# A change to a kernel

A Trainium2 kernel in raw Bass for eight cores. Each change is traced through the code before it is run; then its result is given, and at the end why.

## The inputs

From the reference program:

~~~python
kernel_name = 'mk_prb_d1_jaxref_2048_a8fe0f'
def setup_inputs(seed: int = 0):
    np.random.seed(seed)
    _w = jnp.asarray
    def _L0_attn_setup():
        import jax, jax.numpy as jnp
        import numpy as np
        D_MODEL = 2048
        N_HEADS = 16
        D_K = D_MODEL // N_HEADS
        EPS = 1e-06
        key = jax.random.key(seed)
        ks = jax.random.split(key, 9)
        s = 1.0 / np.sqrt(D_MODEL)
        return {'x': jax.random.normal(ks[0], (4, 4096, D_MODEL), dtype=jnp.float32), 'Wq': jax.random.normal(ks[1], (D_MODEL, D_MODEL), dtype=jnp.float32) * s, 'bq': jnp.zeros((D_MODEL,), dtype=jnp.float32), 'Wk': jax.random.normal(ks[2], (D_MODEL, D_MODEL), dtype=jnp.float32) * s, 'bk': jnp.zeros((D_MODEL,), dtype=jnp.float32), 'Wv': jax.random.normal(ks[3], (D_MODEL, D_MODEL), dtype=jnp.float32) * s, 'bv': jnp.zeros((D_MODEL,), dtype=jnp.float32), 'Wo': jax.random.normal(ks[4], (D_MODEL, D_MODEL), dtype=jnp.float32) * s, 'bo': jnp.zeros((D_MODEL,), dtype=jnp.float32)}
    _L0_attn_in = _L0_attn_setup()
    def _L0_ffn_setup():
        import jax, jax.numpy as jnp
        import numpy as np
        HIDDEN = 2048
        INTER = 5504
        LUT_SIZE = 16
        def _ghost_linear(x, idx, lut):
            w = lut[idx]
            return jnp.einsum('bsh,oh->bso', x, w)
        key = jax.random.key(seed)
        k_x, k_lut, k_g, k_u, k_d = jax.random.split(key, 5)
        x = jax.random.normal(k_x, (2, 4096, HIDDEN), dtype=jnp.float32)
        lut = jax.random.normal(k_lut, (LUT_SIZE,), dtype=jnp.float32) * 0.02
        gate_idx = jax.random.randint(k_g, (INTER, HIDDEN), 0, LUT_SIZE, dtype=jnp.int32)
        up_idx = jax.random.randint(k_u, (INTER, HIDDEN), 0, LUT_SIZE, dtype=jnp.int32)
        down_idx = jax.random.randint(k_d, (HIDDEN, INTER), 0, LUT_SIZE, dtype=jnp.int32)
        return {'x': x, 'lut': lut, 'gate_idx': gate_idx, 'up_idx': up_idx, 'down_idx': down_idx}
    _L0_ffn_in = _L0_ffn_setup()
    _d = {
        "L0_attn_x": _L0_attn_in["x"],
        "L0_attn_Wq": _L0_attn_in["Wq"],
        "L0_attn_bq": _L0_attn_in["bq"],
        "L0_attn_Wk": _L0_attn_in["Wk"],
        "L0_attn_bk": _L0_attn_in["bk"],
        "L0_attn_Wv": _L0_attn_in["Wv"],
        "L0_attn_bv": _L0_attn_in["bv"],
        "L0_attn_Wo": _L0_attn_in["Wo"],
        "L0_attn_bo": _L0_attn_in["bo"],
        "L0_ffn_lut": _L0_ffn_in["lut"],
        "L0_ffn_gate_idx": _L0_ffn_in["gate_idx"],
        "L0_ffn_up_idx": _L0_ffn_in["up_idx"],
        "L0_ffn_down_idx": _L0_ffn_in["down_idx"],
    }
    _x0 = _d["L0_attn_x"]
    _d["L0_attn_x"] = jax.random.normal(jax.random.fold_in(jax.random.key(seed), 1), (2, 4096, 2048), dtype=_x0.dtype)
    del _x0
    return _d
~~~

## The kernel

This version passes the check below. Parts that the changes do not touch are left out, as marked.

~~~python
import contextlib
import numpy as np
import ml_dtypes
import concourse.bass as bass
import concourse.mybir as mybir
from concourse.bass_utils import run_bass_kernel_spmd
F32 = mybir.dt.float32
BF16 = mybir.dt.bfloat16
I8 = mybir.dt.int8
I32 = mybir.dt.int32
U16 = mybir.dt.uint16
U8 = mybir.dt.uint8
AF = mybir.ActivationFunctionType
ALU = mybir.AluOpType
D = 2048
H = 16
S = 4096
T = 1024
NT = 32
OT = 8
FT = 6
DC = 16
IC = 43
NG = 2 * IC
NK = 3 * IC
NU = 4 * NT
NS = 3
WCH = 16
NW3 = 6
NVF = 6
LN_EPS = 1e-5
Z_EPS = 1e-6
def unit(u):
    if u < 4 * FT:
        return u % FT, u // FT
    return u // 4, u % 4
def first_unit(t):
    return t if t < FT else 4 * t
def vec_pairs(k):
    if k < 56:
        return 0 if k % 8 in (0, 3, 6) else 1
    if k < 64:
        return 1
    if k < 96:
        return 2 if k % 4 == 3 else 1
    return 1 if k % 4 == 3 else 2
def act_planes(k):
    return 8 - vec_pairs(k)
def ring_no(k, i):
    return 7 * k + (i - 1, i, i if i < VEC2 else i + 1)[vec_pairs(k)]
def min_needs(k, m):
    return PL0[k] + (m + 2, m + 1, m + 1 if m < VEC2 else m)[vec_pairs(k)]
# ... lines 53 to 56 left out
PL_ALL = PL0[NK]
# ... lines 58 to 60 left out
def planes_by_unit():
    out, n = [], 2
    for u in range(NU):
        if u >= 5:
            n += 2 if u < 7 else (4 if u % 5 == 0 else 3)
        out.append(n)
    return out
KW = 8
PL_A = planes_by_unit()
PL_Q = [PL_A[-1] + 13 * (g + 1) // 8 for g in range(2 * H)]
KS = 0
while PL0[KS + 2] <= PL_Q[-1]:
    KS += 2
PL_G = [PL_Q[-1] + 6 * (ic + 1) + (ic + 1) // 8 for ic in range(IC)]
PL_D = [PL_G[-1] + 43 + 46 * q for q in range(4)]
NCH = WCH + IC
NEV = NCH - 8 - (WCH - 1) + 1
def tile_at(planes):
    return max(k for k in range(NK + 1) if PL0[k] <= planes)
PRE_K = [tile_at(PL_G[-1]) + d for d in (2, 9, 16, 23)]
KA = tile_at(PL_A[NU - 7]) + 2
KF = tile_at(PL_Q[20])
KACT = tile_at(PL_G[IC - 4])
def gi_sync(k):
    return k < KW + 2 or KA <= k < KS + 2
def gi_act(k):
    return k >= KACT
def gi_count(k):
    return sum(1 for i in range(k % 2, k + 1, 2) if gi_sync(i) == gi_sync(k) and gi_act(i) == gi_act(k))
OIC = 4
def build():
    nc = bass.Bass("TRN2", target_bir_lowering=False, dynamic_dma_scratch_size=4096)
    xb = nc.dram_tensor("xb", [S, D], F32, kind="ExternalInput").ap()
    wk = nc.dram_tensor("wk", [4, 128, DC * 512], F32, kind="ExternalInput").ap()
    wv = nc.dram_tensor("wv", [4, 128, DC * 512], F32, kind="ExternalInput").ap()
    wq = nc.dram_tensor("wq", [4, 128, DC * 512], F32, kind="ExternalInput").ap()
    wo = nc.dram_tensor("wo", [4, 128, WCH * 512], F32, kind="ExternalInput").ap()
    bk = nc.dram_tensor("bk", [1, D], F32, kind="ExternalInput").ap()
    bv = nc.dram_tensor("bv", [128, D], F32, kind="ExternalInput").ap()
    xt = nc.dram_tensor("xt", [NT - FT, 128, D], F32, kind="ExternalInput").ap()
    bq = nc.dram_tensor("bq", [128, H], F32, kind="ExternalInput").ap()
    bo = nc.dram_tensor("bo", [128, D], F32, kind="ExternalInput").ap()
    gidx = nc.dram_tensor("gidx", [NK, 128, 2 * D], I8, kind="ExternalInput").ap()
    lut16 = nc.dram_tensor("lut16", [1, 16], F32, kind="ExternalInput").ap()
    dkc = nc.dram_tensor("dkc", [128, NT], F32, kind="ExternalInput").ap()
    epr = nc.dram_tensor("epr", [1, T], F32, kind="ExternalInput").ap()
    eye_in = nc.dram_tensor("eye_in", [128, 128], BF16, kind="ExternalInput").ap()
    y = nc.dram_tensor("y", [T, D], F32, kind="ExternalOutput").ap()
    wh = nc.dram_tensor("wh", [NK, 128, D], BF16, kind="Internal").ap()
    mrow = nc.dram_tensor("mrow", [NT - FT, 256], F32, kind="Internal").ap()
    rd = nc.dram_tensor("rd", [H, T], F32, kind="Internal").ap()
    es = contextlib.ExitStack()
    with es:
        def sb(stack, name, shape, dt):
            return stack.enter_context(nc.sbuf_tensor(name, shape, dt))
        def ps(name, shape, dt):
            return es.enter_context(nc.psum_tensor(name, shape, dt))
        def sem(name):
            return es.enter_context(nc.semaphore(name))
# ... lines 120 to 158 left out
        wk_bf = sb(esA, "wk_bf", [128, 4, DC, 512], BF16)
# ... lines 160 to 175 left out
        kfirst = sb(esS, "kfirst", [128, 8, 512], BF16)
# ... lines 177 to 188 left out
        QT = sb(esQ, "QT", [128, H, T], BF16)
# ... lines 190 to 219 left out
        xo = [sb(esD, f"xo{i}", [128, 512], F32) for i in range(4)] + xoB
        esD.close()
        wos = [wo_s0, wo_s1, wo_s2]
        kvb = [ps(f"kvb{i}", [128, 512], F32) for i in range(5)]
        pp = [ps(f"pp{i}", [128, 512], F32) for i in range(2)]
        with nc.psum_tensor("ps_t", [128, 8, 128], BF16) as ps_t:
# ... lines 226 to 234 left out
        dbank = [kvb[4], pp[0], pp[1], ps_o, kvb[0], kvb[1], kvb[2], kvb[3]]
# ... lines 236 to 272 left out
        s_k = sem("s_k")
        s_v = sem("s_v")
        s_kv = sem("s_kv")
        s_ke = sem("s_ke")
        s_ve = sem("s_ve")
# ... lines 278 to 306 left out
        s_ye = sem("s_ye")
        s_y = [sem(f"s_y{i}") for i in range(8)]
        def x_slot(t):
            return t % 4
        def x_round(t):
            return t // 4 + 1
        def xn_slot(t):
            return t % 3
        def xT(t, dc):
            if t < OT:
                return xown[:, dc, t * 128 : (t + 1) * 128]
            return xmid[t % 2][:, dc, :]
        def xT_half(t, g):
            return xown[:, g * 8 : (g + 1) * 8, t * 128 : (t + 1) * 128]
        def gi_sem(k):
            return (s_gia if gi_act(k) else s_gis if gi_sync(k) else s_gi)[k % 2]
        def dec_idx(eng, k):
            if k >= 2:
                eng.wait_ge(s_pl, PL0[k - 1])
                if vec_pairs(k - 2):
                    eng.wait_ge(s_mn, 7 * (k - 2) + (1, 1, VEC2 + 1)[vec_pairs(k - 2)])
            eng.dma_start(out=gi[k % 2][:], in_=gidx[k, :, :]).then_inc(gi_sem(k), 16)
        def dec_out(eng, k):
            eng.wait_ge(s_mn, 7 * (k + 1))
            eng.dma_start(out=wh[k, :, :], in_=wdec[k % 2][:].bitcast(BF16)).then_inc((s_whs if k < KS else s_wh)[k % 2], 16)
        def wh_done(eng, k):
            if k < KS:
                eng.wait_ge(s_whs[k % 2], 16 * (k // 2 + 1))
            else:
                eng.wait_ge(s_wh[k % 2], 16 * ((k - KS) // 2 + 1))
        rsc = []
        act_at = [0, 0]
        def dec_act(scalar, upto):
            while PL0[act_at[0]] + act_at[1] < min(upto, PL_ALL):
                k, i = act_at
                if i == 0:
                    scalar.wait_ge(s_e, k + 1)
                if i == 0 and vec_pairs(k) == 0:
                    if k >= 2:
                        wh_done(scalar, k - 2)
                    out = wdec[k % 2]
                else:
                    n = ring_no(k, i)
                    if n >= NS:
                        scalar.wait_ge(s_mn, n - NS + 1)
                    out = pln[n % NS]
                p = i if vec_pairs(k) else (i + 7) % 8
                scalar.activation(out[:], gi[k % 2][:].bitcast(BF16), AF.Abs, bias=bi8[:, p : p + 1],
                                  scale=rsc[p]).then_inc(s_pl, 1)
                if i == 0 and k + 1 < NK and gi_act(k + 1):
                    dec_idx(scalar, k + 1)
                act_at[1] += 1
                if act_at[1] == act_planes(k):
                    act_at[0], act_at[1] = k + 1, 0
        def dec_code(vector, k):
            w32 = gi[k % 2][:].bitcast(I32)
            vector.wait_ge(gi_sem(k), 16 * gi_count(k))
            vector.tensor_scalar(w32, w32, 0x0E010E01, 0x30003000, ALU.bitwise_and,
                                 ALU.bitwise_or).then_inc(s_e, 1)
        def pair_no(k):
            return 2 * PAIR0[k]
        def pair_xor(vector, k, i, w):
            vector.tensor_scalar(w[:].bitcast(I32), gi[k % 2][:].bitcast(I32), swi[:, i : i + 1], None,
                                 ALU.bitwise_xor).then_inc(s_pr, 1)
        def pair_pick(vector, i, w):
            vector.tensor_scalar(w[:], w[:], hi[:, i : i + 1], lo[:, i : i + 1], ALU.mult,
                                 ALU.max).then_inc(s_pr, 1)
        dve_at = [0]
        def dec_dve(vector, upto):
            while dve_at[0] < 7 * NK:
                k, m = divmod(dve_at[0], 7)
                need = min_needs(k, m)
                if need > upto:
                    return
                v, nxt = vec_pairs(k), vec_pairs(k + 1) if k + 1 < NK else 0
                w2 = pln[(7 * k + VEC2) % NS]
                if not (v == 2 and m == VEC2):
                    vector.wait_ge(s_pl, need)
                if m == 0:
                    if v:
                        vector.wait_ge(s_pr, pair_no(k) + 2)
                elif m in (1, 3) or (m == 2 and v < 2):
                    vector.drain()
                else:
                    vector.wait_ge(s_mn, 7 * k + m)
                vector.tensor_tensor(wdec[k % 2][:], wdec[k % 2][:], pln[(7 * k + m) % NS][:],
                                     ALU.min).then_inc(s_mn, 1)
                if v == 2 and m == 1:
                    vector.wait_ge(s_mn, 7 * k + 1)
                    pair_xor(vector, k, 6, w2)
                elif v == 2 and m == 2:
                    vector.wait_ge(s_pr, pair_no(k) + 3)
                    pair_pick(vector, 6, w2)
                elif m == 3 and k + 1 < NK:
                    dec_code(vector, k + 1)
                elif m == 4 and nxt:
                    vector.wait_ge(s_e, k + 2)
                    if k >= 1:
                        wh_done(vector, k - 1)
                    pair_xor(vector, k + 1, 7, wdec[(k + 1) % 2])
                elif m == 5 and nxt:
                    vector.wait_ge(s_pr, pair_no(k + 1) + 1)
                    pair_pick(vector, 7, wdec[(k + 1) % 2])
                dve_at[0] += 1
        def ln_root(scalar, t):
            scalar.wait_ge(s_var, t + 1)
            scalar.activation(sdev[:], mv[:, 1:2], AF.Sqrt, bias=lneps[:, 0:1]).then_inc(s_sq, 1)
        def ln_stats(vector, t):
            x_t = xts[x_slot(t)]
            vector.wait_ge(s_x[x_slot(t)], 16 * x_round(t))
            for c in range(4):
                vector.bn_stats(st6[:, c, :], x_t[:, c * 512 : (c + 1) * 512])
            vector.drain()
            vector.bn_aggr(mv[:], st6[:])
            vector.drain().then_inc(s_var, 1)
        def ln_scale(vector, t):
            vector.wait_ge(s_sq, t + 1)
            if t >= 2:
                vector.wait_ge(s_n1, t - 1)
            r = rstd[:, t % 2 : t % 2 + 1]
            vector.reciprocal(r, sdev[:])
            vector.drain()
            vector.scalar_tensor_tensor(nbias[:, t % 2 : t % 2 + 1], mv[:, 0:1], -1.0, r,
                                        ALU.mult, ALU.mult).then_inc(s_rs, 1)
        def ln_norm_lead(vector, t):
            x_t, xn = xts[x_slot(t)], xns[xn_slot(t)]
            if t >= 3:
                vector.wait_ge(s_t, 2 * (t - 2))
            vector.tensor_scalar(xn[:, 0:1024], x_t[:, 0:1024], mv[:, 0:1], rstd[:, t % 2 : t % 2 + 1],
                                 ALU.subtract, ALU.mult).then_inc(s_n0, 1)
        def ln_norm_act(scalar, t):
            x_t, xn = xts[x_slot(t)], xns[xn_slot(t)]
            scalar.wait_ge(s_rs, t + 1)
            if t >= 3:
                scalar.wait_ge(s_t, 2 * (t - 2))
            scalar.activation(xn[:, 1024:2048], x_t[:, 1024:2048], AF.Identity,
                              bias=nbias[:, t % 2 : t % 2 + 1],
                              scale=rstd[:, t % 2 : t % 2 + 1]).then_inc(s_n1, 1)
        def own_evict_a(scalar, t):
            scalar.wait_ge(s_t, 2 * t + 1)
            scalar.copy(xT_half(t, 0), ps_t[:]).then_inc(s_xa, 1)
        def own_evict_b(vector, t):
            vector.wait_ge(s_t, 2 * t + 2)
            vector.tensor_copy(xT_half(t, 1), ps_u).then_inc(s_xb, 1)
        def bias_mm(tensor, j):
            tensor.matmul(kfirst_bank[j][:], ones_r[:], bk_rowb[:, j * 512 : (j + 1) * 512],
                          start=True, stop=True).then_inc(s_bp, 1)
        def bias_evict(scalar, j):
            scalar.wait_ge(s_bp, j + 1)
            scalar.copy(bk_bf[:, j * 512 : (j + 1) * 512], kfirst_bank[j][:]).then_inc(s_be, 1)
        def own_pe(tensor, t):
            xn = xns[xn_slot(t)]
            for g in range(2):
                tensor.wait_ge(s_n1 if g else s_n0, t + 1)
                if t:
                    tensor.wait_ge(s_xb if g else s_xa, t)
                for c in range(8):
                    dc = g * 8 + c
                    i = tensor.transpose((ps_u if g else ps_t)[:, c, :],
                                         xn[:, dc * 128 : (dc + 1) * 128], eye_sb[:])
                i.then_inc(s_t, 1)
        def mid_load_half(sync, p, g):
            if p == FT and g == 0:
                sync.wait_ge(s_t, 2 * 4)
            else:
                sync.wait_ge(s_hs, 2 * (p - FT) + g)
            sync.dma_start(out=xh[:], in_=xb[p * 128 : (p + 1) * 128,
                                             g * 1024 : (g + 1) * 1024]).then_inc(s_xh, 16)
        def mid_load_xt(sync, p):
            if p == FT:
                sync.wait_ge(s_n0, 5)
                sync.wait_ge(s_n1, 5)
            else:
                sync.wait_ge(s_xc, p - FT)
            sync.dma_start(out=xtf[:], in_=xt[p - FT, :, :]).then_inc(s_xt, 16)
        def mid_row_out(sync, p):
            if p < OT:
                sync.wait_ge(s_ms, p - FT + 1)
            else:
                sync.wait_ge(s_var, p + 1)
            if p > FT:
                sync.wait_ge(s_md, 16 * (p - FT))
            if p < OT:
                sync.dma_start(out=mrw[:], in_=ms[:]).then_inc(s_mo, 16)
            else:
                sync.dma_start(out=mrw[:, 0:128], in_=mv[:, 0:1]).then_inc(s_mo, 16)
        def mid_row_put(sync, p):
            n = 256 if p < OT else 128
            sync.wait_ge(s_mo, 16 * (p - FT + 1))
            sync.dma_start(out=mrow[p - FT : p - FT + 1, 0:n], in_=mrw[:, 0:n]).then_inc(s_md, 16)
        def mid_row_in(sync, p):
            n = 256 if p < OT else 128
            sync.wait_ge(s_md, 16 * (p - FT + 1))
            sync.dma_start(out=mb[:, 0:n],
                           in_=mrow[p - FT : p - FT + 1, 0:n].to_broadcast([128, n])).then_inc(s_mb, 16)
        def mid_stats(vector, p, g):
            vector.wait_ge(s_xh, 16 * (2 * (p - FT) + g + 1))
            vector.bn_stats(st6[:, 2 * g, :], xh[:, 0:512])
            vector.bn_stats(st6[:, 2 * g + 1, :], xh[:, 512:1024]).then_inc(s_hs, 1)
            if g == 1:
                vector.drain()
                vector.bn_aggr(mv[:], st6[:])
                vector.drain().then_inc(s_var, 1)
        def mid_scale(vector, p):
# ... lines 511 to 517 left out
            if p >= OT + 2:
                vector.wait_ge(s_ve, first_unit(p - 1))
            vector.reciprocal(r, sdev[:])
            vector.drain()
# ... lines 522 to 538 left out
        def k_bank(u):
            if u < FT:
                return kfirst_bank[u]
            if u < FT + 3:
                return (ps_o, pp[0], kvb[4])[u - FT]
            return kvbank[(2 * (u - FT) - 4) % 3]
        def v_bank(u):
            if u < FT:
                return vfirst_bank[u]
            if u < FT + 3:
                return (pp[1], ps_o, pp[0])[u - FT]
            return kvbank[(2 * (u - FT) - 3) % 3]
        def k_buf(u):
            if u == FT + 2:
                return kfirst[:, 0, :]
            return kfirst[:, u, :] if u < FT else kbuf[u % 2][:]
        def v_buf(u):
            if u == FT + 2:
                return vfirst[:, 0, :, :]
            return vfirst[:, u, :, :] if u < FT else vbuf[u % 2][:]
        def k_first(tensor, u, c):
            if c == 0:
# ... lines 561 to 564 left out
                elif u == 5:
                    tensor.wait_ge(s_ke, 5)
                tensor.wait_ge(s_xa, u + 1)
            elif c == 2:
                tensor.wait_ge(s_xb, u + 1)
            if u == 0:
                tensor.wait_ge(s_wk0[c], 16)
            for dc in range(4 * c, 4 * c + 4):
                i = tensor.matmul(k_bank(u)[:], xT(u, dc), wk_bf[:, 0, dc, :],
                                  start=(dc == 0), stop=(dc == DC - 1))
            if c == 3:
                i.then_inc(s_k, 1)
        def v_first(tensor, u, c):
            if c == 0:
                if u < 3:
                    tensor.wait_ge(s_ke, u + 1)
                elif u == 4:
                    tensor.wait_ge(s_ke, 4)
                elif u == 5:
                    tensor.wait_ge(s_ve, 1)
            if u == 0:
                tensor.wait_ge(s_wv0[c], 16)
            for dc in range(4 * c, 4 * c + 4):
                i = tensor.matmul(v_bank(u)[:], xT(u, dc), wv_bf[:, 0, dc, :],
                                  start=(dc == 0), stop=(dc == DC - 1))
            if c == 3:
                i.then_inc(s_v, 1)
        def k_mm(tensor, u):
            t, j = unit(u)
            if u == FT + 2:
                tensor.wait_ge(s_xb, FT)
            elif u == FT + 3:
                tensor.wait_ge(s_ve, u - 2)
            elif u > FT + 3:
                tensor.wait_ge(s_ve, u - 1)
            if t >= FT and j == 0:
                tensor.wait_ge(s_xc, t - FT + 1)
            if t == 0 and j > 0:
                tensor.wait_ge(s_wk[j], 64)
            kb = k_bank(u)
            for dc in range(DC):
                i = tensor.matmul(kb[:], xT(t, dc), wk_bf[:, j, dc, :],
                                  start=(dc == 0), stop=(dc == DC - 1))
            i.then_inc(s_k, 1)
        def v_mm(tensor, u):
            t, j = unit(u)
            if t == 0 and j > 1:
                tensor.wait_ge(s_wv[j], 64)
            if FT < u < FT + 3:
                tensor.wait_ge(s_ke, u)
            elif u == FT + 3:
                tensor.wait_ge(s_ve, u - 1)
            elif u > FT + 3:
                tensor.wait_ge(s_ke, u)
            vp = v_bank(u)
            for dc in range(DC):
                if u == FT and dc % 4 == 0:
                    tensor.wait_ge(s_wv1[dc // 4], 16)
                i = tensor.matmul(vp[:], xT(t, dc), wv_bf[:, j, dc, :],
                                  start=(dc == 0), stop=(dc == DC - 1))
            i.then_inc(s_v, 1)
        def buf_free(eng, u):
            if u == FT + 2:
                eng.wait_ge(s_kv, 1)
            elif u > FT + 2:
                eng.wait_ge(s_kv, u - 1)
        def k_evict(vector, u):
            t, j = unit(u)
            kd, vd = k_buf(u), v_buf(u)
            vector.wait_ge(s_k, u + 1)
            buf_free(vector, u)
            if t < OT:
                vector.tensor_tensor(kd, k_bank(u)[:], bk_bf[:, j * 512 : (j + 1) * 512], ALU.add)
            else:
                vector.scalar_tensor_tensor(kd, k_bank(u)[:], mrs[:, t % 2 : t % 2 + 1],
                                            bk_bf[:, j * 512 : (j + 1) * 512], ALU.mult, ALU.add)
            if u < 4 * FT or j < 2:
                vector.tensor_copy(vd[:, :, 128], dk_sb[:, t : t + 1].to_broadcast([128, 4]))
            vector.drain()
            vector.tensor_scalar(kd, kd, 0.0, None, ALU.max).then_inc(s_ke, 1)
        def v_evict(scalar, u):
            scalar.wait_ge(s_v, u + 1)
            buf_free(scalar, u)
            if u == 0:
                scalar.wait_ge(s_dk, 16)
            t = unit(u)[0]
            sc = dk_sb[:, t : t + 1] if t < OT else mvs[:, t % 2 : t % 2 + 1]
            scalar.activation(v_buf(u)[:, :, 0:128], v_bank(u)[:].rearrange("p (a b) -> p a b", a=4),
                              AF.Copy, scale=sc).then_inc(s_ve, 1)
        def kv_mm(tensor, u):
            t, j = unit(u)
            kb, vb = k_buf(u), v_buf(u)
            tensor.wait_ge(s_ke, max(u + 1, FT))
            tensor.wait_ge(s_ve, max(u + 1, 4))
            for h4 in range(4):
                h = 4 * j + h4
                st, sp = t == 0 and h in (0, 3, 6, 9, 12), t == NT - 1
                lhs = kb[:, h4 * 128 : (h4 + 1) * 128]
                if h < 15:
                    i = tensor.matmul(kvb[h // 3][:, (h % 3) * 129 : (h % 3) * 129 + 129], lhs,
                                      vb[:, h4, :], start=st, stop=sp, skip_group_check=True)
                else:
                    tensor.matmul(kvb[0][:, 387:512], lhs, vb[:, h4, 0:125],
                                  start=st, stop=sp, skip_group_check=True)
                    i = tensor.matmul(kvb[1][:, 387:391], lhs, vb[:, h4, 125:129],
                                      start=st, stop=sp, skip_group_check=True)
            i.then_inc(s_kv, 1)
        def kv_evict(vector, h):
            vector.scalar_tensor_tensor(
                KV_sb[:, h, 0:128], bv_sb[:, h * 128 : (h + 1) * 128], ksum[:, h : h + 1],
                kvb[h // 3][:, (h % 3) * 129 : (h % 3) * 129 + 128], ALU.mult, ALU.add)
        def kv_evict_last(vector):
            vector.scalar_tensor_tensor(KV_sb[:, 15, 0:125], bv_sb[:, 1920:2045], ksum[:, 15:16],
                                        kvb[0][:, 387:512], ALU.mult, ALU.add)
            vector.scalar_tensor_tensor(KV_sb[:, 15, 125:128], bv_sb[:, 2045:2048], ksum[:, 15:16],
                                        kvb[1][:, 387:390], ALU.mult, ALU.add)
            vector.memset(ksx[:], 0.0)
            vector.drain()
            vector.tensor_copy(ksx[:].rearrange("p (j i) c -> p j (i c)", j=4)[:, :, 0:100:33],
                               ksum[:].rearrange("p (j i) -> p j i", j=4))
        def keep_busy(tensor, n):
            for _ in range(n):
                tensor.matmul(kvb[1][:, 0:128], eye_sb[:], eye_sb[:], start=True, stop=True)
        def z_mm(tensor):
            for h2 in range(2):
                for i in range(4):
                    for j in range(4):
                        h = 4 * j + i
                        mm = tensor.matmul(obank[h2][32 * j : 32 * j + 32, :], ksx[:, h, :],
                                           QT[:, h, h2 * 512 : (h2 + 1) * 512],
                                           start=(i == 0), stop=(i == 3))
                mm.then_inc(s_z, 1)
        def z_inv(vector):
            vector.wait_ge(s_ep, 16)
            for h2 in range(2):
                vector.wait_ge(s_z, h2 + 1)
                vector.tensor_tensor(rz[:, h2 * 512 : (h2 + 1) * 512], obank[h2][:],
                                     rz[:, h2 * 512 : (h2 + 1) * 512], ALU.add)
            vector.drain()
            vector.reciprocal(rz[:], rz[:]).then_inc(s_rz, 1)
        def rz_out(sync):
            sync.wait_ge(s_rz, 1)
            for j in range(4):
                sync.dma_start(out=rd[4 * j : 4 * j + 4, :], in_=rz[32 * j : 32 * j + 4, :]).then_inc(s_rd, 16)
        def rb_in(sync, h):
            if h == 0:
                sync.wait_ge(s_rd, 64)
            elif h >= 2:
                sync.wait_ge(s_oe, 2 * h - 2)
            sync.dma_start(out=rb[h % 2][:], in_=rd[h : h + 1, :].to_broadcast([128, T])).then_inc(s_rb[h % 2], 16)
        def o_mm(tensor, g):
            h, h2 = divmod(g, 2)
            if g < 2:
                tensor.wait_ge(s_rz, 1)
            else:
                tensor.wait_ge(s_oe, g - 1)
            tensor.matmul(obank[h2][:], KV_sb[:, h, :], QT[:, h, h2 * 512 : (h2 + 1) * 512],
                          start=True, stop=True).then_inc(s_ot, 1)
        def o_norm(vector, g):
            h, h2 = divmod(g, 2)
            vector.wait_ge(s_ot, g + 1)
            vector.wait_ge(s_rb[h % 2], 16 * (h // 2 + 1))
            vector.tensor_tensor(OTs[:, h, h2 * 512 : (h2 + 1) * 512], obank[h2][:],
                                 rb[h % 2][:, h2 * 512 : (h2 + 1) * 512], ALU.mult).then_inc(s_oe, 1)
        def wo_free(n):
            return NEV * (n // 2) + 1 + n % 2
        def w3_wait(eng, n):
            q, ic = divmod(4 * n + 3, IC)
            if ic < IC - 8:
                eng.wait_ge(s_ch, NEV * q + ic + 3)
            else:
                eng.wait_ge(s_d, 8 * (q + 1))
        with nc.Block() as blk:
            @blk.sync
            def _(sync):
# ... lines 740 to 760 left out
                for u in range(4, NU):
# ... lines 762 to 775 left out
                    if u == 124:
                        sync.wait_ge(s_xc, NT - FT)
                        sync.dma_start(out=bv_sb[:], in_=bv).then_inc(s_bv, 16)
                    while PL0[kd + 1] <= PL_A[u]:
# ... lines 780 to 783 left out
                    for p in range(FT, OT + 1):
                        if u == 4 * p - 10:
                            mid_load_half(sync, p, 0)
                        elif u == 4 * p - 7 and p < OT:
                            mid_load_half(sync, p, 1)
                            mid_load_xt(sync, p)
                        elif u == 4 * p - 5 and p < OT:
                            mid_row_out(sync, p)
                            mid_row_put(sync, p)
# ... lines 793 to 803 left out
                for k in range(3, NG):
# ... lines 805 to 813 left out
                    elif k == 9:
                        rb_in(sync, 0)
                    elif k % 4 == 3 and 1 <= (k - 7) // 4 < H:
                        rb_in(sync, (k - 7) // 4)
                n3 = 0
                for q in range(4):
# ... lines 820 to 822 left out
                    for t in range(8):
                        if q > 0:
                            sync.wait_ge(s_y[t], 16 * q)
                        sync.dma_start(out=xo[t][:],
                                       in_=xb[t * 128 : (t + 1) * 128,
                                              q * 512 : (q + 1) * 512]).then_inc(s_xo[t], 16)
                    last = IC - 2 if q == 3 else NW3 + (q * IC + IC - 8 - 4) // 4
                    while n3 < last:
                        if n3 >= NW3:
                            w3_wait(sync, n3 - NW3)
                        k = NG + n3
                        wh_done(sync, k)
                        sync.dma_start(out=w3r[n3 % NW3][:],
                                       in_=wh[k, :, :]).then_inc(s_w3[n3 % NW3], 16)
                        n3 += 1
                    for t in range(8):
                        sync.wait_ge(s_ye, 8 * q + t + 1)
                        sync.dma_start(out=y[t * 128 : (t + 1) * 128, q * 512 : (q + 1) * 512],
                                       in_=xo[t][:]).then_inc(s_y[t], 16)
                for t in range(8):
                    sync.wait_ge(s_y[t], 16 * 4)
            @blk.gpsimd
            def _(gpsimd):
                gpsimd.memset(ones_r[:], 1.0)
                gpsimd.memset(lneps[:], LN_EPS)
                for i in range(8):
                    gpsimd.memset(ebase[:, i : i + 1], float(2.0 ** (38 - 4 * i)))
                gpsimd.drain().then_inc(s_cst, 1)
                gpsimd.wait_ge(s_lut, 16)
                for c in range(4):
                    gpsimd.dma_start(out=wk_bf[:, 0, 4 * c : 4 * c + 4, :],
                                     in_=wk[0, :, c * 2048 : (c + 1) * 2048]).then_inc(s_wk0[c], 16)
                for c in range(4):
                    gpsimd.dma_start(out=wv_bf[:, 0, 4 * c : 4 * c + 4, :],
                                     in_=wv[0, :, c * 2048 : (c + 1) * 2048]).then_inc(s_wv0[c], 16)
                for j in range(1, 4):
# ... lines 859 to 863 left out
                    else:
                        gpsimd.wait_ge(s_kv, FT + 3)
                    for c in range(4):
                        gpsimd.dma_start(out=wk_bf[:, j, 4 * c : 4 * c + 4, :],
# ... lines 868 to 873 left out
                kd = KW
                for u in range(8, NU):
                    if u >= 124:
                        j = u - 124
                        gpsimd.wait_ge(s_k, u + 1)
                        for c in range(4):
                            gpsimd.dma_start(out=wq_bf[:, j, 4 * c : 4 * c + 4, :],
                                             in_=wq[j, :, c * 2048 : (c + 1) * 2048]).then_inc(s_wq[j], 16)
                    while kd < KS and PL0[kd + 1] <= PL_A[u]:
                        if not gi_sync(kd + 2):
                            dec_idx(gpsimd, kd + 2)
                        kd += 1
                for k in range(KS, NK):
                    if not gi_act(k + 2):
                        dec_idx(gpsimd, k + 2)
                    if k < NK - 2:
# ... lines 890 to 895 left out
                    for q in range(4):
                        c = k - PRE_K[q]
                        if q < 3 and 0 <= c < 4:
                            s = 2 * (q + 1) + c // 2
                            if s == 2:
# ... lines 901 to 905 left out
                        if PRE_K[q] <= k < PRE_K[q] + 4:
                            for t in (2 * (k - PRE_K[q]), 2 * (k - PRE_K[q]) + 1):
                                gpsimd.wait_ge(s_xo[t], 16 * (q + 1))
                                gpsimd.dma_start(out=xo[t][:], in_=bo[:, q * 512 : (q + 1) * 512],
                                                 accum_op=ALU.add).then_inc(s_pre[t], 16)
            @blk.scalar
            def _(scalar):
                for p in range(8):
                    rsc.append(scalar.alloc_register(f"rsc{p}"))
                scalar.wait_ge(s_lut, 16)
                scalar.copy(lut_b[:], lut_s[:]).then_inc(s_lb, 1)
                scalar.wait_ge(s_bk, 16)
                scalar.copy(bk_rowb[:], bk_row[:]).then_inc(s_br, 1)
                scalar.wait_ge(s_cst, 1)
                for t in range(4):
                    ln_root(scalar, t)
                    if t == 1:
                        bias_evict(scalar, 2)
                    ln_norm_act(scalar, t)
                    if t == 0:
                        bias_evict(scalar, 0)
                    own_evict_a(scalar, t)
                    if t < 2:
                        bias_evict(scalar, (1, 3)[t])
                scalar.wait_ge(s_sc8, 1)
                for p in range(8):
                    scalar.reg_load(rsc[p], sc8[0:1, p : p + 1].bitcast(I32))
                for t in (4, 5):
                    ln_root(scalar, t)
                    ln_norm_act(scalar, t)
                    own_evict_a(scalar, t)
                dec_act(scalar, PL_A[4])
                for u in range(FT):
                    v_evict(scalar, u)
                for u in range(FT, NU):
                    if u > 28 and u % 4 == 1 and u < NU - 4:
                        dec_act(scalar, PL_A[u - 1] + 1)
                        ln_root(scalar, u // 4 + 1)
                    elif u in range(4 * FT - 5, 4 * OT - 5, 4):
                        dec_act(scalar, PL_A[u - 1] + 1)
                        ln_root(scalar, (u + 5) // 4)
                    dec_act(scalar, PL_A[u])
                    v_evict(scalar, u)
                dec_act(scalar, PL_Q[-1])
                for ic in range(IC):
                    for h2 in range(2):
                        dec_act(scalar, PL_G[ic] - (4, 2)[h2])
                        scalar.wait_ge(s_g, 2 * ic + h2 + 1)
                        if ic > 0:
                            scalar.wait_ge(s_h, 2 * ic + h2 - 1)
                        scalar.activation(silu[h2][:], bank[(4 * ic + h2) % 6][:],
                                          AF.Silu).then_inc(s_si, 1)
                    dec_act(scalar, PL_G[ic])
                dec_act(scalar, PL_ALL)
            @blk.vector
            def _(vector):
                ln_stats(vector, 0)
                ln_scale(vector, 0)
                ln_norm_lead(vector, 0)
                for t in range(1, 4):
                    ln_stats(vector, t)
                    own_evict_b(vector, t - 1)
                    ln_scale(vector, t)
                    ln_norm_lead(vector, t)
                own_evict_b(vector, 3)
                vector.wait_ge(s_lp, 1)
                vector.tensor_copy(lutw[:], kvb[0][:, 0:16])
                vector.drain()
                vector.tensor_copy(patf[:], lutw[:].bitcast(U16))
                vector.drain()
                vector.tensor_scalar(patm[:], patf[:], 2048.0, None, ALU.is_lt)
                vector.drain()
                vector.scalar_tensor_tensor(patd[:], patf[:], 32768.0, patm[:], ALU.subtract, ALU.mult)
# ... lines 979 to 981 left out
                pr = patf[:].rearrange("p (a b) -> p a b", b=2)
                vector.tensor_tensor(sc8[:], pr[:, :, 0], pr[:, :, 1], ALU.add)
                vector.drain()
                vector.wait_ge(s_cst, 1)
                vector.scalar_tensor_tensor(bi8[:], sc8[:], -128.0, pr[:, :, 0], ALU.mult, ALU.subtract)
                vector.drain()
                vector.tensor_tensor(sc8[:], sc8[:], ebase[:], ALU.mult)
                vector.tensor_tensor(hi[:], pr[:, :, 0], pr[:, :, 1], ALU.max)
                vector.tensor_tensor(lo[:], pr[:, :, 0], pr[:, :, 1], ALU.min)
                vector.tensor_tensor(swf[:], pr[:, :, 0], pr[:, :, 1], ALU.is_gt)
# ... lines 992 to 996 left out
                for i in (6, 7):
                    vector.tensor_scalar(swi[:, i : i + 1], swt[:, i : i + 1],
                                         0x30003000 + i * 0x02000200, None, ALU.bitwise_or)
                vector.drain().then_inc(s_sc8, 1)
                vector.wait_ge(s_be, 4)
# ... lines 1002 to 1017 left out
                for u in range(FT, NU):
# ... lines 1019 to 1021 left out
                    for o in range(FT, OT):
# ... lines 1023 to 1026 left out
                        elif u == 4 * o - 5:
                            mid_scale(vector, o)
                    if u >= 27 and r == 3 and p + 1 < NT:
                        mid_stats(vector, p + 1, 0)
                    elif u >= 28 and p < NT:
                        if r == 0:
                            mid_stats(vector, p, 1)
# ... lines 1034 to 1041 left out
                for g in range(2 * H):
                    h, h2 = divmod(g, 2)
                    vector.wait_ge(s_q, g + 1)
                    vector.tensor_scalar(QT[:, h, h2 * 512 : (h2 + 1) * 512], qbank[g % 3][:],
                                         bq_sb[:, h : h + 1], 0.0, ALU.add, ALU.max).then_inc(s_qe, 1)
                    if g == 0:
                        vector.wait_ge(s_kv, NU)
                        for b in range(5):
                            vector.tensor_copy(
                                ksum[:, 3 * b : 3 * b + 3],
                                kvb[b][:, 0:387].rearrange("p (a b) -> p a b", a=3)[:, :, 128])
                        vector.tensor_copy(ksum[:, 15:16], kvb[1][:, 390:391])
                        vector.drain()
                        vector.wait_ge(s_bv, 16)
# ... lines 1056 to 1062 left out
                    if ic == 2:
                        z_inv(vector)
                    for h2 in range(2):
                        dec_dve(vector, PL_G[ic] - (3, 1)[h2])
                        vector.wait_ge(s_si, 2 * ic + h2 + 1)
                        vector.wait_ge(s_u, 2 * ic + h2 + 1)
                        vector.tensor_tensor(hT[:, ic, h2 * 512 : (h2 + 1) * 512], silu[h2][:],
                                             bank[(4 * ic + 2 + h2) % 6][:], ALU.mult).then_inc(s_h, 1)
                    if OIC <= ic < OIC + 2 * H:
                        o_norm(vector, ic - OIC)
                for q in range(4):
                    dec_dve(vector, PL_D[q] if q < 3 else PL_ALL)
                    for t in range(8):
                        vector.wait_ge(s_d, 8 * q + t + 1)
                        vector.wait_ge(s_pre[t], 16 * (q + 1))
                        vector.tensor_tensor(xo[t][:], dbank[t][:], xo[t][:], ALU.add).then_inc(s_ye, 1)
                        if t % 2:
                            dec_dve(vector, min(PL_D[q] + t, PL_ALL))
            @blk.tensor
            def _(tensor):
                tensor.wait_ge(s_lb, 1)
                tensor.wait_ge(s_cst, 1)
                tensor.matmul(kvb[0][:, 0:16], ones_r[:], lut_b[:], start=True, stop=True).then_inc(s_lp, 1)
                tensor.wait_ge(s_eye, 16)
                keep_busy(tensor, 24)
                tensor.wait_ge(s_br, 1)
                for j in range(4):
                    bias_mm(tensor, j)
                own_pe(tensor, 0)
                keep_busy(tensor, 28)
                own_pe(tensor, 1)
# ... lines 1094 to 1128 left out
                    v_first(tensor, 5, c)
                tensor.wait_ge(s_sc8, 1)
                for u in range(3):
                    kv_mm(tensor, u)
                k_mm(tensor, FT)
                for u in range(3, FT):
                    kv_mm(tensor, u)
                k_mm(tensor, FT + 1)
                k_mm(tensor, FT + 2)
                v_mm(tensor, FT)
                v_mm(tensor, FT + 1)
                kv_mm(tensor, FT)
                v_mm(tensor, FT + 2)
                kv_mm(tensor, FT + 1)
                for u in range(FT + 3, NU):
                    k_mm(tensor, u)
                    v_mm(tensor, u)
                    kv_mm(tensor, u - 1)
                tensor.wait_ge(s_ve, NU - 1)
                for h in range(H):
                    j, c0 = h // 4, (h % 4) * 128
                    if h % 4 == 0:
                        tensor.wait_ge(s_wq[j], 64)
                    for h2 in range(2):
                        g = 2 * h + h2
                        if g == 1:
                            tensor.wait_ge(s_ke, NU)
                        elif g == 2:
                            tensor.wait_ge(s_ve, NU)
                        elif g >= 3:
                            tensor.wait_ge(s_qe, g - 2)
                        for dc in range(DC):
                            i = tensor.matmul(qbank[g % 3][:], wq_bf[:, j, dc, c0 : c0 + 128],
                                              xown[:, dc, h2 * 512 : (h2 + 1) * 512],
                                              start=(dc == 0), stop=(dc == DC - 1))
                        i.then_inc(s_q, 1)
                        if g == 0:
                            kv_mm(tensor, NU - 1)
                tensor.wait_ge(s_kvs, 1)
                for ic in range(IC):
                    for m in range(2):
                        k = 2 * ic + m
                        tensor.wait_ge(s_wr[k % 3], 16 * (k // 3 + 1))
                        for h2 in range(2):
# ... lines 1173 to 1175 left out
                            if g >= 6:
                                pic, r = divmod(g - 6, 4)
                                tensor.wait_ge(s_si if r < 2 else s_h, 2 * pic + r % 2 + 1)
                            for dc in range(DC):
                                i = tensor.matmul(bank[g % 6][:], wring[k % 3][:, dc * 128 : (dc + 1) * 128],
                                                  xown[:, dc, h2 * 512 : (h2 + 1) * 512],
                                                  start=(dc == 0), stop=(dc == DC - 1))
                            i.then_inc(s_u if m else s_g, 1)
                    if ic == 1:
# ... lines 1185 to 1188 left out
                for q in range(4):
                    def mm(t, c):
                        if c < WCH:
                            s = 2 * q + c // 8
                            if c % 8 == 0:
                                tensor.wait_ge(s_wos[s % 3], 32 * (s // 3 + 1))
                            return tensor.matmul(dbank[t][:], OTs[:, c, t * 128 : (t + 1) * 128],
                                                 wos[s % 3][:, c % 8, :], start=(c == 0), stop=False,
                                                 skip_group_check=True)
                        ic = c - WCH
                        n3, r = divmod(q * IC + ic, 4)
# ... lines 1200 to 1211 left out
                    for t in range(8):
# ... lines 1213 to 1219 left out
                        else:
                            tensor.wait_ge(s_ye, 8 * (q - 1) + t + 1)
                        for c in range(8):
                            i = mm(t, c)
# ... lines 1224 to 1238 left out
_NC_CACHE = [None]
# ... lines 1240 to 1242 left out
    def f32(a):
        return np.ascontiguousarray(np.asarray(a, np.float32))
    def colblocks(w):
        wT = f32(np.asarray(w).T)
        return f32(wT.reshape(DC, 128, 4, 512).transpose(2, 1, 0, 3)).reshape(4, 128, DC * 512)
    def rows(b):
        return f32(np.broadcast_to(f32(b).reshape(1, D), (128, D)))
# ... lines 1250 to 1292 left out
~~~

## The check

Each version is built for the chip and then run in the instruction-level simulator with its race detector on. The run must end, and the outputs must be finite and agree with the reference within bounds. A version can fail by a data race, a semaphore race, a deadlock, NaN or inf, wrong values, a read of memory that it has not written, or a refusal by the build. The simulator fills memory that was never written with NaN and refuses most reads of bytes that still belong to an earlier tile.

## Change 1, to the kernel above

~~~diff
--- before.py
+++ after.py
@@ -589,7 +589,7 @@
                                   start=(dc == 0), stop=(dc == DC - 1))
             if c == 3:
                 i.then_inc(s_v, 1)
-        def k_mm(tensor, u):
+        def k_mm(tensor, u, kv=None):
             t, j = unit(u)
             if u == FT + 2:
                 tensor.wait_ge(s_xb, FT)
@@ -605,7 +605,10 @@
             for dc in range(DC):
                 i = tensor.matmul(kb[:], xT(t, dc), wk_bf[:, j, dc, :],
                                   start=(dc == 0), stop=(dc == DC - 1))
-            i.then_inc(s_k, 1)
+                if dc == DC - 1:
+                    i.then_inc(s_k, 1)
+                if kv is not None and dc % 4 == 3:
+                    kv_head(tensor, kv, dc // 4)
         def v_mm(tensor, u):
             t, j = unit(u)
             if t == 0 and j > 1:
@@ -651,24 +654,28 @@
             sc = dk_sb[:, t : t + 1] if t < OT else mvs[:, t % 2 : t % 2 + 1]
             scalar.activation(v_buf(u)[:, :, 0:128], v_bank(u)[:].rearrange("p (a b) -> p a b", a=4),
                               AF.Copy, scale=sc).then_inc(s_ve, 1)
-        def kv_mm(tensor, u):
+        def kv_head(tensor, u, h4):
             t, j = unit(u)
             kb, vb = k_buf(u), v_buf(u)
-            tensor.wait_ge(s_ke, max(u + 1, FT))
-            tensor.wait_ge(s_ve, max(u + 1, 4))
+            if h4 == 0:
+                tensor.wait_ge(s_ke, max(u + 1, FT))
+                tensor.wait_ge(s_ve, max(u + 1, 4))
+            h = 4 * j + h4
+            st, sp = t == 0 and h in (0, 3, 6, 9, 12), t == NT - 1
+            lhs = kb[:, h4 * 128 : (h4 + 1) * 128]
+            if h < 15:
+                i = tensor.matmul(kvb[h // 3][:, (h % 3) * 129 : (h % 3) * 129 + 129], lhs,
+                                  vb[:, h4, :], start=st, stop=sp, skip_group_check=True)
+            else:
+                tensor.matmul(kvb[0][:, 387:512], lhs, vb[:, h4, 0:125],
+                              start=st, stop=sp, skip_group_check=True)
+                i = tensor.matmul(kvb[1][:, 387:391], lhs, vb[:, h4, 125:129],
+                                  start=st, stop=sp, skip_group_check=True)
+            if h4 == 3:
+                i.then_inc(s_kv, 1)
+        def kv_mm(tensor, u):
             for h4 in range(4):
-                h = 4 * j + h4
-                st, sp = t == 0 and h in (0, 3, 6, 9, 12), t == NT - 1
-                lhs = kb[:, h4 * 128 : (h4 + 1) * 128]
-                if h < 15:
-                    i = tensor.matmul(kvb[h // 3][:, (h % 3) * 129 : (h % 3) * 129 + 129], lhs,
-                                      vb[:, h4, :], start=st, stop=sp, skip_group_check=True)
-                else:
-                    tensor.matmul(kvb[0][:, 387:512], lhs, vb[:, h4, 0:125],
-                                  start=st, stop=sp, skip_group_check=True)
-                    i = tensor.matmul(kvb[1][:, 387:391], lhs, vb[:, h4, 125:129],
-                                      start=st, stop=sp, skip_group_check=True)
-            i.then_inc(s_kv, 1)
+                kv_head(tensor, u, h4)
         def kv_evict(vector, h):
             vector.scalar_tensor_tensor(
                 KV_sb[:, h, 0:128], bv_sb[:, h * 128 : (h + 1) * 128], ksum[:, h : h + 1],
@@ -837,10 +844,14 @@
                         n3 += 1
                     for t in range(8):
                         sync.wait_ge(s_ye, 8 * q + t + 1)
+                        if q == 3 and t == 7:
+                            sync.dma_start(out=y[t * 128 : (t + 1) * 128, 1536:1792],
+                                           in_=xo[t][:, 0:256]).then_inc(s_y[t], 16)
+                            continue
                         sync.dma_start(out=y[t * 128 : (t + 1) * 128, q * 512 : (q + 1) * 512],
                                        in_=xo[t][:]).then_inc(s_y[t], 16)
                 for t in range(8):
-                    sync.wait_ge(s_y[t], 16 * 4)
+                    sync.wait_ge(s_y[t], 16 * (5 if t == 7 else 4))
             @blk.gpsimd
             def _(gpsimd):
                 gpsimd.memset(ones_r[:], 1.0)
@@ -957,6 +968,8 @@
                                           AF.Silu).then_inc(s_si, 1)
                     dec_act(scalar, PL_G[ic])
                 dec_act(scalar, PL_ALL)
+                scalar.wait_ge(s_ye, 33)
+                scalar.dma_start(out=y[896:1024, 1792:2048], in_=xo[7][:, 256:512]).then_inc(s_y[7], 16)
             @blk.vector
             def _(vector):
                 ln_stats(vector, 0)
@@ -1075,6 +1088,11 @@
                     for t in range(8):
                         vector.wait_ge(s_d, 8 * q + t + 1)
                         vector.wait_ge(s_pre[t], 16 * (q + 1))
+                        if q == 3 and t == 7:
+                            for c in (0, 256):
+                                vector.tensor_tensor(xo[t][:, c : c + 256], dbank[t][:, c : c + 256],
+                                                     xo[t][:, c : c + 256], ALU.add).then_inc(s_ye, 1)
+                            continue
                         vector.tensor_tensor(xo[t][:], dbank[t][:], xo[t][:], ALU.add).then_inc(s_ye, 1)
                         if t % 2:
                             dec_dve(vector, min(PL_D[q] + t, PL_ALL))
@@ -1141,9 +1159,9 @@
                 v_mm(tensor, FT + 2)
                 kv_mm(tensor, FT + 1)
                 for u in range(FT + 3, NU):
-                    k_mm(tensor, u)
+                    k_mm(tensor, u, u - 2)
                     v_mm(tensor, u)
-                    kv_mm(tensor, u - 1)
+                kv_mm(tensor, NU - 2)
                 tensor.wait_ge(s_ve, NU - 1)
                 for h in range(H):
                     j, c0 = h // 4, (h % 4) * 128
~~~

### Trace

1. The diff, hunk by hunk.
 - `k_mm` takes `kv=None`. It increments `s_k` on the `dc == 15` matmul, and after dc 3, 7, 11 and 15 it calls `kv_head(tensor, kv, dc // 4)`.
 - `kv_mm` is split into `kv_head`, with waits on `s_ke` and `s_ve` at head 0 and the `s_kv` increment at head 3. It touches `kvb[0..4]`, `k_buf` and `v_buf`.
 - Sync stores only columns 1536:1792 for q=3, t=7, and the final wait on `s_y[7]` becomes 80.
 - Scalar waits for `s_ye` 33 and stores the other half from `xo[7][:, 256:512]`.
 - Vector splits the last add into two halves, each incrementing `s_ye`.
 - The tensor loop calls `k_mm(tensor, u, u - 2)` then `v_mm`, with `kv_mm(tensor, NU - 2)` after the loop.

2. Output tail. Does `s_ye` count correctly? After q=0..2 it is 24, and t=0..6 of q=3 bring it to 31. The first half makes 32 and the second 33. Sync waits 8*3+7+1 = 32 and reads columns 0:256, which are done. Scalar waits 33 and reads 256:512, also done. `s_y[7]` is 48 after three rounds, and two DMAs give 80, the largest value it can reach, so wait 80 needs both. The earlier wait `16 * q` reaches at most 48, before either new store. The skipped `dec_dve` belongs to `t % 2` with q=3, after `dec_dve(vector, PL_ALL)` had already finished everything that upto permits. This part closes. Scalar's queue has nothing after its new DMA, and the operands are SBUF to DRAM.

3. Heads placed inside an open K group. Does an interleaved kv matmul disturb `kb`? For u >= 9, `k_bank` is one of the three `kvbank` entries, whose definition is in a left-out line. The kv heads go to `kvb[h // 3]` (head 15 to `kvb[0]` and `kvb[1]`), which accumulate for the whole loop, so the passing code already has to keep `kvbank` apart from them. The `start` flags of kv matmuls are set only at t == 0 for heads 0, 3, 6, 9, 12. In the loop, u=12 (t=0, j=2) has head 9, and u=18 (j=3) has head 12. Each clears only its own kvb bank, so the K group's bits survive.

4. Which units are now accumulated? Before the loop the lines are `kv_mm` for 0..5, then `kv_mm(tensor, FT)` = 6 and `kv_mm(tensor, FT + 1)` = 7. The last is a context line in the hunk, and it stays. First trip of the loop, u = FT+3 = 9: `k_mm(tensor, 9, 7)` runs heads of unit 7. Second trip, u=10: unit 8. Last trip, u=127: unit 125. Then `kv_mm(NU - 2)` is 126, and g == 0 of the Q loop does 127. So unit 7 is done twice, and every other unit once, for 129 increments of `s_kv` rather than 128.

5. What does the second pass over unit 7 do to values? `unit(7)` is (1, 1): t=1, heads 4..7, in `kvb[1]` and `kvb[2]`. `st` is False, so it adds a second time tile 1's product into four heads. Those heads' KV sums and ksum are off by one tile of 32. That is a finite error.

6. What does it do to the counts? `buf_free` for u > 8 waits `s_kv >= u - 1`, meant as units 0..u-2 finished. Once the duplicate has finished, the count after unit n is n+2 (the duplicate itself takes it from 8 to 9). First trip: `k_evict(9)` waits `s_k >= 10` and `s_kv >= 8`. The value 8 is already met by the first pass over unit 7. `s_k` reaches 10 on the dc=15 matmul, and `kv_head(7, 3)` is issued after it. That head reads `kbuf[1][:, 384:512]` and `vbuf[1][:, 3, :]`. `k_evict(9)` writes all of `kbuf[1]`, and `vd[:, :, 128]` of `vbuf[1]`. No wait stands between them.

7. Does the same hold in a middle trip? u=60: `kv_head(58, 3)` follows the matmul that raises `s_k` to 61. `k_evict(60)` needs `s_kv >= 59`. After unit 57 the count is 59, so the wait is already met while head 3 of unit 58 is still reading `kbuf[0]`. Vector writes `kbuf[0]` in `k_evict(60)`. PE ordering does not help, because both increments that `k_evict(60)` waits for, `s_k` to 61 and `s_kv` to 59, are raised before head 3; the `s_kv` increment that takes it to 60 would cover it, but is not waited for. With a correct count the wait would cover that head, so it is the extra count that opens this hole. `v_evict(60)` waits `s_v >= 61`, raised after head 3 in PE order; the Trainium skill's tensor engine page says matmuls complete in program order, so V data outside column 128 is covered.

8. The end of the stream: `vector.wait_ge(s_kv, NU)` before ksum is read from `kvb[b]`. After `kv_mm(NU - 2)` the count is 128 = NU. Vector then needs only `s_q >= 1`, raised by the g=0 group, while `kv_mm(tensor, NU - 1)` is issued right after that group. Unit 127 is (31, 3), so its matmuls write `kvb[4]`, `kvb[0]` and `kvb[1]` while Vector's ksum copies may read them. Nothing orders these. The skill's PSUM page describes two engines on one bank and quadrant at once as a collision. This repeats the fault independently.

9. Other `s_kv` readers. `gpsimd.wait_ge(s_kv, FT + 3)` = 9 was satisfied by units 0..8; now it is satisfied by the duplicate of 7, before unit 8 reads `kfirst[:, 0, :]` and `vfirst[:, 0, :, :]`. Which memory the following `wk_bf` load shares with them is in left-out lines, so nothing is claimed there.

10. Can it stop? `k_mm(10)` waits `s_ve >= 9`, which is `v_evict(8)`, needing only `v_mm(8)` and `s_kv >= 1`. `kv_head(8, 0)` waits `s_ke >= 9` and `s_ve >= 9`, neither needing anything from the current trip. `v_mm(u)` waits `s_ke >= u`, which is `k_evict(u - 1)`, needing `s_kv >= u - 2`, met by an earlier trip. There is no cycle. Every count only becomes easier to meet.

11. Weighing. The duplicate of unit 7 spoils values in any schedule, but that is seen only when outputs are compared. The unordered overlap of `kv_head(7, 3)` with `k_evict(9)` comes at the loop's first trip, returns on later trips and again at the ksum reads, and does not depend on timing for a detector that follows semaphores. The forecast is that the race detector reports first, with wrong values behind it.

Verdict before the run: it fails with a data race (chance of passing: 2 in 100).

### Result

The version failed with a data race.

~~~text
RaceCondition: Single-core race (core 0)
WRITE(wk_bf) without proper synchronization with prior op WRITE(kfirst) which is DVE instruction #108, but this WRITE is only synchronized with DVE instructions through #101. The current op is SDMA packets on SWDGE queue 0 (qPoolDynamic) engines 0,1,2,3,4,5,6,7,8,9,10,11,12,13,14,15 (#24 on engine 0).
Prior Instruction I-4589 : DVE TensorScalarPtr out=[dt.bfloat16@kfirst_set:[[4096, 128], [1, 512]]] in=[dt.bfloat16@kfirst_set:[[4096, 128], [1, 512]], 0] op0=AluOpType.max reverse0=False op1=AluOpType.bypass reverse1=False apply_transpose=False is_tensor_scalar_addr=False is_scalar_tensor_tensor=False is_tensor_tensor_scan=False negate_second_output=False  update:S[s_ke]++1
Current Instruction I-1158 :  PL DMACopy out=[dt.bfloat16@wk_bf_set+24576:[[32768, 128], [1, 2048]]] in=[dt.float32@wk_set+3145728:[[8192, 128], [1, 2048]]] queue=qPoolDynamic mode=Copy oob_is_err=True cce_op=AluOpType.bypass single_packet=False ant_dge_precooked=False  update:S[s_wk3]+=16
~~~

## Trying a fix

Steps 4 and 9 found it: the duplicate unit 7 satisfies `s_kv` 9 early. The message supplies the overlap: DMA I-1158 fills `wk_bf` for `j == 3` over `kfirst`, ordered only through DVE #101, not #108, the `ALU.max` of `k_evict(8)`. Unit 7 needs one pass, inside `k_mm(9)`.

~~~diff
--- before.py
+++ after.py
@@ -1158,5 +1158,4 @@
                 kv_mm(tensor, FT)
                 v_mm(tensor, FT + 2)
-                kv_mm(tensor, FT + 1)
                 for u in range(FT + 3, NU):
                     k_mm(tensor, u, u - 2)
~~~

Unit 7 now runs once, in the first loop trip, so `s_kv` 9 again means units 0 to 8 and 128 means all. `k_evict(u)` waits for head 3 of unit u - 2, and `v_mm(u)` needs only units up to u - 3, so no cycle appears. The split store counts 80 and 33 add up. The remaining risk is a left-out line that relied on `s_k` covering unit u - 2. Chance of passing: 88 in 100.

The patched version passed the check.

The run confirms that one pass over unit 7 closes the fault, though the patched version was not run on a chip. The patch cures it, adds no wait and gives up no part of the change. The cause's "Unit 7 needs one pass, inside `k_mm(9)`" is too narrow about the place: the pass ahead of the loop could be the one kept. The split store passed along with it, not tested alone.

## Why change 1 failed

A count vouches only for the increments that compose it; the rule follows from the code and the message. Before the change the ninth increment of `s_kv` was unit 8's own, issued after a wait for `s_ke` of 9. A chip would be harmed: heads 4 to 6 gain tile 1 twice on every schedule, and weights and K data may contend for the same bytes, since nothing orders the load after `k_evict(8)`. Head 7's extra operands may already be partly overwritten.

The trace in hindsight. Step 4 decided it, and its count of 129 holds. Two details are too broad. Step 5 takes the extra product to be tile 1's for all four heads, but by step 6 the operands of head 7 may be overwritten first. Step 10 says that `v_mm(u)` waits for `s_ke` of at least u, but for u = 9 the code waits for `s_ve` of at least 8; that is `v_evict(7)`, for which `buf_free` waits on nothing, so no deadlock follows. Neither changes the verdict. Step 9 named the very wait behind the report and rightly left open which memory is shared, since the allocation is left out. Step 11 put the `kv_head(7, 3)` and `k_evict(9)` pair forward; that pair and the ksum pair of step 8 follow from the printed waits but were not reported. The patched version has neither: `k_evict(60)` again waits for units 0 to 58, and 128 again includes unit 127. The doubled product is gone too. Step 3 rested partly on the left-out `kvbank`; the passing run shows no conflict there.

To carry over. When a pipelined loop is shifted by one more unit, list the units handled before, in and after it and check that each occurs once; then recheck every wait on the shared counter, including those on other engines that free memory by it.
